# Level-2 counting and ranking, its PSUM banks, and the waits around the level-2 and level-3 pipeline

A Trainium2 kernel in raw Bass, reviewed for correctness before it was run.

## The reference

~~~python
import numpy as np
import jax
import jax.numpy as jnp
def _softmax(x, axis=-1):
    return jax.nn.softmax(x, axis=axis)
def _gelu(x):
    return jax.nn.gelu(x, approximate=True)
def _silu(x):
    return jax.nn.silu(x)
def _sigmoid(x):
    return jax.nn.sigmoid(x)
def _layernorm(x, axis=-1, eps=1e-05):
    m = jnp.mean(x, axis=axis, keepdims=True)
    v = jnp.var(x, axis=axis, keepdims=True)
    return (x - m) / jnp.sqrt(v + eps)
def _scatter_add(tgt, idx, src, axis=0):
    return tgt.at[idx].add(src)
def _segment_sum(src, seg, n):
    return jax.ops.segment_sum(src, seg, n)
kernel_name = 'mk_rec_standalone_d1_rec_r8_3b5bcd'
def setup_inputs(seed: int=0):
    np.random.seed(seed)
    _w = jnp.asarray
    def _rec_inputs():
        import jax
        import jax.numpy as jnp
        _rk = jax.random.key(seed)
        r_user_indices = jax.random.randint(jax.random.fold_in(_rk, 1), (2048,), 0, 1000, jnp.int32)
        return r_user_indices
    r_user_indices = _rec_inputs()
    def _L0_rec_setup():
        import jax, jax.numpy as jnp
        import numpy as np
        U, I, D, L, NNZ = (1000, 2000, 64, 2, 96000)
        N = U + I
        key = jax.random.key(seed)
        ks = jax.random.split(key, 10)
        return {'user_indices': jnp.arange(U, dtype=jnp.int64) if jax.config.jax_enable_x64 else jnp.arange(U, dtype=jnp.int32), 'item_indices': jnp.arange(I, dtype=jnp.int32), 'adj_rows': jax.random.randint(ks[0], (NNZ,), 0, N, dtype=jnp.int32), 'adj_cols': jax.random.randint(ks[1], (NNZ,), 0, N, dtype=jnp.int32), 'adj_vals': jax.random.uniform(ks[2], (NNZ,), dtype=jnp.float32), 'user_emb': 0.1 * jax.random.normal(ks[3], (U, D), dtype=jnp.float32), 'item_emb': 0.1 * jax.random.normal(ks[4], (I, D), dtype=jnp.float32), 'gc_W': 0.05 * jax.random.normal(ks[5], (L, D, D), dtype=jnp.float32), 'gc_b': jnp.zeros((L, D), dtype=jnp.float32), 'bi_W': 0.05 * jax.random.normal(ks[6], (L, D, D), dtype=jnp.float32), 'bi_b': jnp.zeros((L, D), dtype=jnp.float32)}
    _L0_rec_all = _L0_rec_setup()
    _L0_rec_in = {k: v for k, v in _L0_rec_all.items() if k in ('item_indices', 'adj_rows', 'adj_cols', 'adj_vals', 'user_emb', 'item_emb', 'gc_W', 'gc_b', 'bi_W', 'bi_b')}
    del _L0_rec_all
    return {'r_user_indices': r_user_indices, 'L0_rec_item_indices': _L0_rec_in['item_indices'], 'L0_rec_adj_rows': _L0_rec_in['adj_rows'], 'L0_rec_adj_cols': _L0_rec_in['adj_cols'], 'L0_rec_adj_vals': _L0_rec_in['adj_vals'], 'L0_rec_user_emb': _L0_rec_in['user_emb'], 'L0_rec_item_emb': _L0_rec_in['item_emb'], 'L0_rec_gc_W': _L0_rec_in['gc_W'], 'L0_rec_gc_b': _L0_rec_in['gc_b'], 'L0_rec_bi_W': _L0_rec_in['bi_W'], 'L0_rec_bi_b': _L0_rec_in['bi_b']}
def reference(r_user_indices, L0_rec_item_indices, L0_rec_adj_rows, L0_rec_adj_cols, L0_rec_adj_vals, L0_rec_user_emb, L0_rec_item_emb, L0_rec_gc_W, L0_rec_gc_b, L0_rec_bi_W, L0_rec_bi_b):
    import jax
    import jax.numpy as jnp
    def _L0_rec_ref(user_indices, item_indices, adj_rows, adj_cols, adj_vals, user_emb, item_emb, gc_W, gc_b, bi_W, bi_b):
        import jax, jax.numpy as jnp
        import numpy as np
        U, I, D, L, NNZ = (1000, 2000, 64, 2, 96000)
        N = U + I
        ego = jnp.concatenate([user_emb[user_indices], item_emb[item_indices]], axis=0)
        n_nodes = ego.shape[0]
        all_embeddings = [ego]
        n_layers = gc_W.shape[0]
        for l in range(n_layers):
            side = jax.ops.segment_sum(adj_vals[:, None] * ego[adj_cols], adj_rows, num_segments=n_nodes)
            sum_emb = jax.nn.leaky_relu(side @ gc_W[l].T + gc_b[l], negative_slope=0.01)
            bi_emb = jax.nn.leaky_relu(ego * side @ bi_W[l].T + bi_b[l], negative_slope=0.01)
            ego = sum_emb + bi_emb
            all_embeddings.append(ego)
        all_emb = jnp.concatenate(all_embeddings, axis=1)
        n_users = user_indices.shape[0]
        u_g = all_emb[:n_users]
        i_g = all_emb[n_users:]
        scores = u_g @ i_g.T
        return jax.nn.log_softmax(scores, axis=1)
    y = _L0_rec_ref(r_user_indices, L0_rec_item_indices, L0_rec_adj_rows, L0_rec_adj_cols, L0_rec_adj_vals, L0_rec_user_emb, L0_rec_item_emb, L0_rec_gc_W, L0_rec_gc_b, L0_rec_bi_W, L0_rec_bi_b)
    return y
_drawn_inputs = setup_inputs
def setup_inputs(seed=0):
    import zlib
    import numpy as np
    out = dict(_drawn_inputs(seed))
    spreads = {'L0_rec_gc_b': (0.0, 0.1), 'L0_rec_bi_b': (0.0, 0.1)}
    factors = {}
    for name, (base, spread) in spreads.items():
        noise = np.random.default_rng([zlib.crc32(name.encode()), seed]).standard_normal(out[name].shape)
        drawn = base * np.exp(spread * noise) if base else spread * noise
        out[name] = jnp.asarray(drawn.astype(out[name].dtype))
    for name, factor in factors.items():
        out[name] = (out[name] * factor).astype(out[name].dtype)
    return out
~~~

## The kernel before

This version failed with a data race:

~~~text
RaceCondition: Single-core race (core 0)
READ(work_mem) without proper synchronization with prior op WRITE(work_mem) which is DVE instruction #256, but this READ is only synchronized with DVE instructions through #255.
Prior Instruction I-3442 : DVE TensorTensor wait:S[l1_scattered]>=47 out=[dt.bfloat16@work_mem_set+16256:[[37740, 128], [1, 2400]]] in=[dt.bfloat16@iota_b_set+2:[[102, 128], [2, 50], [0, 24], [1, 2]], dt.bfloat16@work_mem_set:[[37740, 128], [0, 50], [1, 48]]] op=AluOpType.is_equal  update:S[l2_bins]++1
Current Instruction I-3443 : DVE TensorTensor out=[dt.bfloat16@work_mem_set+9856:[[37740, 128], [1, 3200]]] in=[dt.bfloat16@work_mem_set+16256:[[37740, 128], [48, 50], [0, 4], [1, 16]], dt.bfloat16@work_mem_set+48:[[37740, 128], [0, 50], [48, 4], [1, 16]]] op=AluOpType.mult 
~~~

Parts that the change does not touch are left out, as marked.

~~~python
from contextlib import ExitStack
import concourse.bass as bass
from concourse import mybir
ALU = mybir.AluOpType
ACT = mybir.ActivationFunctionType
AX = mybir.AxisListType
F32 = mybir.dt.float32
BF16 = mybir.dt.bfloat16
I32 = mybir.dt.int32
U32 = mybir.dt.uint32
I16 = mybir.dt.int16
P = 128
BANK = 512
BATCH = 16
ROUND = 12582912.0
BIG = 8193.0
CB = 125
RB = 60
CHUNK = 500
def build(nc, user_idx, item_idx, adj_rows, adj_cols, adj_vals, user_emb, item_emb,
          gc_W, gc_b, bi_W, bi_b, out):
    NU, NI = user_idx.shape[0], item_idx.shape[0]
    D = user_emb.shape[1]
    L = gc_W.shape[0]
    N = NU + NI
    GRAPH = user_emb.shape[0] + item_emb.shape[0]
    UT = NU // P
    IT = -(-NI // P)
    GT = UT + IT
    LAST = NI - (IT - 1) * P
    NT = -(-N // CB)
    NCOL = NT * CB
    ET = adj_rows.shape[0] // P
    NB1 = GRAPH // CB
    NB2 = GRAPH // RB
    NBATCH = -(-ET // BATCH)
    EP = NBATCH * BATCH
    THIRDS = -(-NBATCH // BATCH)
    SLOTS = THIRDS * BATCH
    GW = 8
    NG = -(-NB2 // GW)
    GROUPS = [(a, min(GW, NB2 - a)) for a in range(0, NB2, GW)]
    THIRD_OF = [min(g // 2, THIRDS - 1) for g in range(NG)]
    SPAN = [(16 * h, (16 if h < THIRDS - 1 else NB2 - 16 * h)) for h in range(THIRDS)]
    PAIRS3 = (NB2 - 16 * (THIRDS - 1)) // 2
    F1 = 5
    F2 = F1 - 1
    PLACE = 64
    SQ = GRAPH // CHUNK
    COUNTS = BANK // 2
    HALF_BANK = GW
    LATE = 3
    HELD = 4
    SPILLED = NB1 - 2 - HELD
    CH = [(a, min(CHUNK, NCOL - a)) for a in range(0, NCOL, CHUNK)]
    NCH = len(CH)
    Q = 4
    QC = NI // Q
    HQ = Q // 2
    TG = 4
    NTG = GT // TG
    NMG = -(-NT // GW)
    OB = 8
    assert 2 * D == P and L == 2 and GRAPH == NB1 * CB == NB2 * RB and N <= OB * BANK
    assert NBATCH % 2 == 1 and NB1 % 2 == 0 and SLOTS > NBATCH and SPILLED % 2 == 0
    with ExitStack() as ctx:
        def sb(name, shape, dt=F32):
            return ctx.enter_context(nc.sbuf_tensor(name, shape, dt))
        def sem(name):
            return ctx.enter_context(nc.semaphore(name))
        class Arena:
            def __init__(self, name, words):
                self.mem, self.at, self.words = sb(name, [P, words]), 0, words
            def take(self, shape, dt=F32):
                n = 1
                for s in shape:
                    n *= s
                w = n if dt in (F32, I32) else -(-n // 2)
                v = self.mem[:, self.at:self.at + w]
                self.at += w
# ... lines 81 to 84 left out
                if len(shape) > 1:
                    v = v.rearrange(f"p ({' '.join(names)}) -> p {' '.join(names)}", **dict(zip(names, shape)))
                return v
            def reuse(self):
                self.at = 0
        ps = ctx.enter_context(nc.psum_tensor("ps", [P, 8, BANK], F32))
        spill = nc.dram_tensor("spilled_blocks", [SPILLED, P, GRAPH], F32, kind="Internal").ap()
        table = nc.dram_tensor("ego_table", [NCOL, D], F32, kind="Internal").ap()
# ... lines 93 to 138 left out
        HB = BATCH // 2
        work_mem = Arena("work_mem", 18870)
        slots1 = work_mem.take([NB1, F1, SLOTS], BF16)
        onehot_slot = work_mem.take([2, HB, P, 2], BF16)
        spread2 = work_mem.take([2, NB2 * F2, BATCH], BF16)
        spread1 = spread2[:, :, 0:NB1 * F1, :]
        bins2 = work_mem.take([2, NB2, SLOTS], BF16)
        slots2 = work_mem.take([2, F2, NB2], BF16)
        place_c = work_mem.take([NB2], I16)
        place_r = work_mem.take([NB2], I16)
        onehot_c = work_mem.take([2, PAIRS3, P, 2], BF16)
        onehot_r = work_mem.take([RB, 2 * PAIRS3], BF16)
        valued = work_mem.take([2, RB, 3, 2 * PAIRS3], BF16)
        matched = work_mem.take([2, BATCH, NB2], BF16)
        bins1 = bins2.rearrange("p a b c -> p (a b c)")[:, 0:2 * NB1 * BATCH].rearrange("p (a b c) -> p a b c", a=2, b=NB1)
        scan1 = work_mem.take([2, NB1, BATCH], BF16)
        work_mem.reuse()
# ... lines 156 to 158 left out
        zb = sb("zb", [P, 2, CHUNK])
        lk = sb("lk", [P, 2, BANK])
        s_iota = zb[:, :, :].rearrange("p a b -> p (a b)")[:, 0:BANK]
        res = work
        junk = held_mem.mem[:, 0:NI // 2].bitcast(BF16)
        names = """idx_loaded w_loaded edges_loaded consts_ready zeroed pool_ready gathered prep_done
            l1_bins rank_rounded l1_rank l1_rank_read l1_slots l1_scattered l1_stored
            tr_ready tr_copied nm_ready nm_copied pads_zeroed
            l2_bins l2_counted l2_count_read l2_rank l2_rank_read l2_slots l2_scattered l2_stored
            l3_places l3_onehot l3_ready l3_built l3_stored lhs_ready side_zeroed side_added
            flag_parts flag_vec flag_sum flag_ready table_written
            s_counted s_staged s_gathered s_scaled s_onehot s_summed s_side
# ... lines 171 to 173 left out
        S = {n: sem(n) for n in names}
        stored_out = [sem("stored_out0"), sem("stored_out1")]
        block_saved = [sem("block_saved0"), sem("block_saved1")]
        NSLOT = 2 + HELD + LATE
        block_back = [sem(f"block_back{i}") for i in range(NSLOT)]
        ORDER = [NB1 - 2, NB1 - 1] + list(range(SPILLED, NB1 - 2)) + list(range(SPILLED))
        NRES = 2 + HELD
        def ring(i):
            s = i % NSLOT
            if s < 2:
                return work[:, s, :]
            if s < NRES:
                return held[:, s - 2, :]
            return late[:, s - NRES, :]
        def side_piece(q):
            return ps[(q % 2) * D:(q % 2) * D + D, q // 2, 0:CHUNK]
        def at(x, k=1):
            return bass.ds(x, k)
        block = ctx.enter_context(nc.Block())
        @block.sync
        def _(sp):
            with nc.allow_non_contiguous_dma("small loads across partitions"):
                sp.dma_start(cols_i[:, :], adj_cols.rearrange("(p t) -> p t", p=P)).then_inc(S["edges_loaded"], 16)
                sp.dma_start(rows_i[:, :], adj_rows.rearrange("(p t) -> p t", p=P)).then_inc(S["edges_loaded"], 16)
                sp.dma_start(vals[:, :], adj_vals.rearrange("(p t) -> p t", p=P)).then_inc(S["edges_loaded"], 16)
                sp.dma_start(idx[:, 0:UT], user_idx.rearrange("(t p) -> p t", p=P)).then_inc(S["idx_loaded"], 16)
                sp.dma_start(idx[:, UT:GT - 1], item_idx[0:(IT - 1) * P].rearrange("(t p) -> p t", p=P)).then_inc(S["idx_loaded"], 16)
                sp.dma_start(idx[0:LAST, GT - 1:GT], item_idx[(IT - 1) * P:NI].rearrange("(p a) -> p a", a=1)).then_inc(S["idx_loaded"], 16)
                sp.wait_ge(S["zeroed"], 1)
# ... lines 203 to 207 left out
            with sp.Fori(0, (SPILLED) // 2) as pair:
                k = 2 * pair
                for j in range(2):
                    sp.wait_ge(S["l3_stored"], k * NG + NG * (j + 1))
                    sp.dma_start(spill[at(k + j), :, :].rearrange("a p c -> p (a c)"), work[:, j, :]).then_inc(block_saved[j], 16)
            for k in range(SPILLED, NB1 - 2):
                sp.wait_ge(S["l3_stored"], NG * (k + 1))
                sp.dma_start(held[:, k - SPILLED, :], work[:, k % 2, :]).then_inc(block_saved[k % 2], 16)
            def bring_back(i):
                if i >= NRES and i < NSLOT:
                    sp.wait_ge(S["l3_built"], NB1 * NG)
                if i >= NSLOT:
                    sp.wait_ge(S["side_added"], NB1 + 1 + i - NSLOT)
# ... lines 221 to 242 left out
            for s in range(2):
                sp.wait_ge(stored_out[s], 16 * (UT // 2))
        @block.gpsimd
        def _(pool):
            ready = S["consts_ready"]
            nc.gpsimd.memset(ones[:, :], 1.0)
            nc.gpsimd.memset(count[:, :], -1.0)
            nc.gpsimd.memset(ident[:, :], 0.0)
            nc.gpsimd.memset(fold[:, :], 0.0)
            nc.gpsimd.memset(s_zero[:, :], 0)
            nc.gpsimd.memset(zeros[:, :], 0.0)
            nc.gpsimd.memset(one_f[:, :], 1.0)
            nc.gpsimd.memset(below[:, :], 1.0 - BIG)
            nc.gpsimd.memset(mask_1[:, :, :], 1.0)
            nc.gpsimd.memset(wblk[:, :, :], 0.0).then_inc(S["zeroed"], 1)
            pool.wait_ge(S["zeroed"], 1)
            nc.gpsimd.memset(mask_1[:, :, 0:1], 0.0)
            nc.gpsimd.affine_select(out=count[:, :], in_=count[:, :], compare_op=ALU.is_ge, fill=0.0,
                                    base=0, pattern=[[-1, P]], channel_multiplier=1)
            nc.gpsimd.iota(iota_b[:, :, :], pattern=[[1, NB2 + 1], [0, 2]], base=0, channel_multiplier=0,
                           allow_small_or_imprecise_dtypes=True)
            nc.gpsimd.iota(iota_1[:, :, :], pattern=[[1, P], [0, 2]], base=int(BIG), channel_multiplier=0,
                           allow_small_or_imprecise_dtypes=True)
            nc.gpsimd.iota(iota_s[:, :, :], pattern=[[1, P + 1], [0, 2]], base=0, channel_multiplier=0,
                           allow_small_or_imprecise_dtypes=True).then_inc(ready, 1)
            pool.wait_ge(ready, 1)
            nc.gpsimd.affine_select(out=count[:, :], in_=count[:, :], compare_op=ALU.not_equal, fill=BIG - 1,
                                    base=0, pattern=[[-1, P]], channel_multiplier=1).then_inc(ready, 1)
            nc.gpsimd.memset(earlier[:, :], 1.0)
            nc.gpsimd.memset(before[:, :], 1.0)
            nc.gpsimd.memset(select[:, :], 0.0)
            nc.gpsimd.affine_select(out=ident[:, :], in_=ident[:, :], compare_op=ALU.not_equal, fill=1.0,
                                    base=0, pattern=[[-1, P]], channel_multiplier=1)
            nc.gpsimd.affine_select(out=fold[:, :], in_=fold[:, :], compare_op=ALU.not_equal, fill=1.0,
                                    base=0, pattern=[[-1, D]], channel_multiplier=1).then_inc(ready, 1)
            pool.wait_ge(ready, 3)
            nc.gpsimd.memset(select[:, SLOTS - 1:SLOTS], 1.0)
            nc.gpsimd.affine_select(out=earlier[:, :], in_=earlier[:, :], compare_op=ALU.is_gt, fill=0.0,
                                    base=0, pattern=[[1, P]], channel_multiplier=-1)
            nc.gpsimd.affine_select(out=before[:, :], in_=before[:, :], compare_op=ALU.is_gt, fill=0.0,
                                    base=0, pattern=[[1, SLOTS]], channel_multiplier=-1).then_inc(ready, 1)
            pool.wait_ge(ready, 4)
            nc.gpsimd.affine_select(out=earlier[:, :], in_=earlier[:, :], compare_op=ALU.not_equal, fill=BIG,
                                    base=0, pattern=[[-1, P]], channel_multiplier=1)
            nc.gpsimd.affine_select(out=fold[:, :], in_=fold[:, :], compare_op=ALU.not_equal, fill=1.0,
                                    base=-D, pattern=[[-1, D]], channel_multiplier=1).then_inc(ready, 1)
            pool.wait_ge(S["idx_loaded"], 48)
            for t in range(GT):
                n = LAST if t == GT - 1 else P
                src = user_emb if t < UT else item_emb
                nc.gpsimd.indirect_dma_start(
                    gath[0:n, t, :], None, src,
                    bass.IndirectOffsetOnAxis(ap=idx[0:n, t:t + 1].bitcast(U32), axis=0)).then_inc(S["gathered"], 16)
            def hand_over(k, j):
                nc.gpsimd.tensor_copy(lhs[0:CB, j, :], ego_nm[0:CB, at(k), :].rearrange("p a d -> p (a d)")).then_inc(S["lhs_ready"], 1)
# ... lines 298 to 305 left out
            def fallback(l):
                if l:
                    pool.wait_ge(S["lk_ready"], l * NCH)
                nc.gpsimd.iota(s_iota, pattern=[[1, BANK]], base=0, channel_multiplier=0,
                               allow_small_or_imprecise_dtypes=True).then_inc(S["s_counted"], 1)
                pool.wait_ge(S["table_written"], 16 * (l + 1))
# ... lines 312 to 324 left out
        def _(pe):
            mm = nc.tensor.matmul
            def rank1_of(m, j):
                pe.wait_ge(S["l1_bins"], 2 * m + 2)
                flat = lambda x: x.rearrange("p b c -> p (b c)")
                if isinstance(m, int):
                    if m >= 2:
                        pe.wait_ge(S["l1_rank_read"], m - 1)
                else:
                    pe.wait_ge(S["l1_rank_read"], m - 1)
                mm(ps[:, 4 + j, 0:NB1 * BATCH], ones[:, :], flat(scan1[:, j]), start=True, stop=False)
                mm(ps[:, 4 + j, 0:NB1 * BATCH], count[:, :], flat(bins1[:, j]), start=False, stop=True).then_inc(S["l1_rank"], 1)
            def scatter1(m, j, first=False):
                pe.wait_ge(S["l1_slots"], m + 1)
                if not first:
                    pe.wait_ge(S["l1_stored"], m - 1)
                for t in range(BATCH):
                    x = mm(ps[:, 6 + j, 0:NB1 * F1], onehot_slot[:, j, t // 2, :, t % 2], spread1[:, j, :, t], start=(t == 0), stop=(t == BATCH - 1))
                x.then_inc(S["l1_scattered"], 1)
            pe.wait_ge(S["consts_ready"], 2)
# ... lines 345 to 360 left out
            for g in range(NTG):
                for i in range(TG):
                    t = g * TG + i
                    n = LAST if t == GT - 1 else P
                    x = nc.tensor.transpose(ps[0:D, g, i * P:i * P + n], gath[0:n, t, :], ident[0:n, 0:n])
                x.then_inc(S["tr_ready"], 1)
# ... lines 367 to 369 left out
                nc.tensor.transpose(ps[:, l, 0:P], wblk[:, l, :], ident[:, :]).then_inc(S["tr_ready"], 1)
            pe.wait_ge(S["tr_copied"], NTG + L)
            for g in range(NMG):
                for i in range(min(GW, NT - g * GW)):
                    a = (g * GW + i) * CB
                    x = nc.tensor.transpose(ps[0:CB, g, i * D:(i + 1) * D], emb01[0:D, a:a + CB], ident[0:D, 0:D])
                x.then_inc(S["nm_ready"], 1)
            pe.wait_ge(S["nm_copied"], NMG)
            def count2_of(c, j, first=False):
                pe.wait_ge(S["l2_bins"], c + 1)
                if not first:
                    pe.wait_ge(S["l2_count_read"], c)
                for t in range(SLOTS):
                    x = mm(ps[0:SLOTS, 3, COUNTS:COUNTS + NB2], select[:, SLOTS - 1 - t:2 * SLOTS - 1 - t], bins2[:, j, :, t],
                           start=(t == 0), stop=(t == SLOTS - 1))
                x.then_inc(S["l2_counted"], 1)
            def rank2_of(c, j, h, first=False):
                if h == 0:
                    pe.wait_ge(S["l2_count_read"], c + 1)
                if not (first and h == 0):
                    pe.wait_ge(S["l2_rank_read"], THIRDS * c + h)
                for b in range(BATCH // HALF_BANK):
                    a = h * BATCH + b * HALF_BANK
                    o = ps[:, 4 + b, 0:NB2 * HALF_BANK].rearrange("p (b c) -> p b c", b=NB2)
                    mm(o, earlier[:, :], bins2[:, j, :, a:a + HALF_BANK], start=True, stop=False)
                    for i in range(HALF_BANK):
                        x = mm(o[:, :, i], before[0:SLOTS, a + i:a + i + 1].to_broadcast([SLOTS, P]), tile_count[0:SLOTS, :],
                               start=False, stop=(i == HALF_BANK - 1), skip_group_check=True)
                x.then_inc(S["l2_rank"], 1)
            def scatter2(c, j, h, first=False):
                pe.wait_ge(S["l2_slots"], THIRDS * c + (h + 1))
                if h == 0 and not first:
                    pe.wait_ge(S["l2_stored"], c)
                w = (j + h) % 2
                for t in range(BATCH):
                    x = mm(ps[:, 3, 0:NB2 * F2], onehot_slot[:, w, t // 2, :, t % 2], spread2[:, w, :, t],
                           start=(h == 0 and t == 0), stop=(h == THIRDS - 1 and t == BATCH - 1))
                x.then_inc(S["l2_scattered"], 1)
            def level3(k, j, g, early):
                a, n = GROUPS[g]
                w = (j + g) % 2
                h = THIRD_OF[g]
                u = (j + h) % 2
                pe.wait_ge(S["l3_ready"], k * THIRDS + (h + 1))
                if not (early and g < 2):
                    pe.wait_ge(S["l3_stored"], k * NG + (g - 1))
                for b in range(n):
                    i = a + b - SPAN[h][0]
                    for v in range(3):
                        x = mm(ps[:, 6 + w, b * RB:(b + 1) * RB], onehot_c[:, u, i // 2, :, i % 2], valued[:, u, :, v, i],
                               start=(v == 0), stop=(v == 2))
                x.then_inc(S["l3_built"], 1)
            def add_side(k, j):
                pe.wait_ge(S["l3_stored"], (k + 1) * NG)
                pe.wait_ge(S["lhs_ready"], k + 1)
                for q in range(SQ):
                    x = mm(side_piece(q), lhs[0:CB, j, :], work[0:CB, j, q * CHUNK:(q + 1) * CHUNK],
                           start=False, stop=True, skip_group_check=True)
                x.then_inc(S["side_added"], 1)
            def step(c, j, l2=True, l3=True, add=True, first=False, more=True):
                if l2:
                    rank2_of(c, j, 0, first)
                if add:
                    add_side(c - 2, j)
                for h in range(THIRDS):
                    if l2 and h + 1 < THIRDS:
                        rank2_of(c, j, h + 1, first)
                    if l2 and more and h == THIRDS - 1:
                        count2_of(c + 1, 1 - j)
                    if l3:
                        for g in range(NG):
                            if THIRD_OF[g] == h:
                                level3(c - 1, 1 - j, g, isinstance(c, int) and c == 1)
                    if l2:
                        scatter2(c, j, h, first)
            count2_of(0, 0, first=True)
            for q in range(SQ):
                mm(side_piece(q), zeros[:, 0:D], zeros[:, 0:CHUNK], start=True, stop=True)
            step(0, 0, l3=False, add=False, first=True)
            step(1, 1, add=False)
            with pe.Fori(1, (NB1 - 2) // 2) as pair:
                c = 2 * pair
                step(c, 0)
                step(c + 1, 1)
            step(NB1 - 2, 0)
            step(NB1 - 1, 1, more=False)
            step(NB1, 0, l2=False)
            pe.wait_ge(S["flag_vec"], 1)
            pe.wait_ge(S["l2_rank_read"], NB1 * THIRDS)
            mm(ps[0:1, 4, 0:1], over[:, 2:3], one_f[:, :], start=True, stop=True).then_inc(S["flag_sum"], 1)
            step(NB1 + 1, 1, l2=False, l3=False)
            pe.wait_ge(S["flag_ready"], 1)
            overflow = pe.value_load(flag[0:1, 0:1])
            def fallback(l):
                pe.wait_ge(S["side_ready"], (l + 1) * SQ)
                def add_tile(t, first):
                    for b in range(OB):
                        pe.wait_ge(S["s_onehot"], t * OB + (l * ET * OB + b + 1))
                        if b == 0:
                            pe.wait_ge(S["s_scaled"], t + (l * ET + 1))
                        mm(ps[0:D, b, :], s_gv[:, :], lk[:, b % 2, :], start=first, stop=True,
                           skip_group_check=True).then_inc(S["s_summed"], 1)
                add_tile(0, True)
                with pe.Fori(1, ET) as t:
                    add_tile(t, False)
                pe.wait_ge(S["s_side"], l + 1)
            for l in range(L):
                if l:
# ... lines 478 to 481 left out
                    for q in range(SQ):
                        mm(side_piece(q), zeros[:, 0:D], zeros[:, 0:CHUNK], start=True, stop=True)
                    for i, k in enumerate(ORDER):
                        if i >= NRES:
                            pe.wait_ge(block_back[i % NSLOT], 16 * (i // NSLOT + (i % NSLOT >= NRES)))
                        for q in range(SQ):
                            x = mm(side_piece(q), ego_nm[0:CB, k, :], ring(i)[0:CB, q * CHUNK:(q + 1) * CHUNK],
                                   start=False, stop=True, skip_group_check=True)
                        x.then_inc(S["side_added"], 1)
                with pe.If(overflow):
                    fallback(l)
                def z_of(k):
# ... lines 494 to 496 left out
                    if n >= 2:
                        pe.wait_ge(S["zb_ready"], n - 1)
                    mm(ps[:, 4 + k % 2, 0:w], wT[:, l, :], stack[:, a:a + w], start=True, stop=True).then_inc(S["z_ready"], 1)
                pe.wait_ge(S["side_ready"], (l + 1) * SQ)
                z_of(0)
                z_of(1)
                for k, (a, w) in enumerate(CH):
                    n = l * NCH + k
                    pe.wait_ge(S["lk_ready"], n + 1)
                    if n >= 2:
                        pe.wait_ge(S["e_copied"], n - 1)
                    mm(ps[0:D, 6 + k % 2, 0:w], fold[:, :], lk[:, k % 2, 0:w], start=True, stop=True).then_inc(S["e_ready"], 1)
                    if l == 0:
                        if k >= 2:
# ... lines 511 to 529 left out
        def _(dve):
# ... lines 531 to 575 left out
            def batch_step(m, j, first=False, last=False):
                read_rank(m, j)
                if not last:
                    bins_of(m + 1, 1 - j)
                if not first:
                    dve.wait_ge(S["l1_scattered"], m - 1)
                times_fields(spread1[:, j], bins1[:, j], NB1, pay[:, :, batch(m)], F1)
                if not last:
                    scan_of(m + 1, 1 - j)
                dve.wait_ge(S["l1_rank_read"], m + 1)
                slot_onehot(j, rank1[:, batch(m)], iota_1[:, :, :]).then_inc(S["l1_slots"], 1)
            def slot_onehot(w, rank, iota):
                o = [P, HB, P, 2]
                return v.tensor_tensor(onehot_slot[:, w], along(iota, o, 1), along(paired(rank), o, 2), ALU.is_equal)
            def times_fields(out, bins, nb, fields, nf):
                o = [P, nb, nf, BATCH]
# ... lines 592 to 601 left out
            dve.wait_ge(S["consts_ready"], 5)
            dve.wait_ge(S["l1_stored"], NBATCH)
            dve.wait_ge(S["l1_scattered"], NBATCH)
            def col_bin(c, f):
                return slots1[:, bass.ds(c, 1), f, :].rearrange("p a c -> p (a c)")
            def bins2_of(c, j):
                v.tensor_tensor(paired(bins2[:, j]), along(iota_b[:, 1:NB2 + 1, :], [P, NB2, SLOTS // 2, 2], 2),
                                along(paired(col_bin(c, 0)), [P, NB2, SLOTS // 2, 2], 1), ALU.is_equal).then_inc(S["l2_bins"], 1)
            def spread_of(c, j, h, first):
                w = (j + h) % 2
                if not (first and h < 2):
                    dve.wait_ge(S["l2_scattered"], c * THIRDS + (h - 1))
                s = slice(h * BATCH, (h + 1) * BATCH)
                fields = slots1[:, bass.ds(c, 1), 1:F1, s].rearrange("p a f c -> p (a f) c")
                times_fields(spread2[:, w], bins2[:, j, :, s], NB2, fields, F2)
            def slots2_of(c, j, h):
                w = (j + h) % 2
                dve.wait_ge(S["l2_rank_read"], c * THIRDS + (h + 1))
                r = rank2[:, bass.ds(c, 1), h * BATCH:(h + 1) * BATCH].rearrange("p a c -> p (a c)")
                v.tensor_copy(r, rk[:, w, :]).then_inc(S["rank_rounded"], 1)
                dve.wait_ge(S["rank_rounded"], c * THIRDS + (h + 1))
                slot_onehot(w, r, iota_s[:, 1:P + 1, :]).then_inc(S["l2_slots"], 1)
            def places_of(k, j):
                dve.wait_ge(S["l2_stored"], k + 1)
                bits = slots2[:, j, 0, :].bitcast(I16)
                v.tensor_scalar(place_c, bits, P - 1, None, ALU.bitwise_and)
                v.tensor_scalar(place_r, bits, 7, None, ALU.logical_shift_right).then_inc(S["l3_places"], 1)
            def level3(k, j, h, early):
                a, n = SPAN[h]
                u = (j + h) % 2
                if h == 0:
                    places_of(k, j)
                if not (early and h < 2):
                    dve.wait_ge(S["l3_built"], k * NG + (4 - NG, 0, 2)[h])
                s, t = slice(a, a + n), slice(0, n // 2)
                if h == 0:
                    dve.wait_ge(S["l3_places"], k + 1)
                if not (early and h == 0):
                    dve.wait_ge(S["l3_ready"], k * THIRDS + h)
                v.tensor_tensor(paired(onehot_r[:, :, 0:n]), along(iota_s[:, PLACE:PLACE + RB, :], [P, RB, n // 2, 2], 2),
                                along(paired(place_r[:, s]), [P, RB, n // 2, 2], 1), ALU.is_equal).then_inc(S["l3_onehot"], 1)
                v.tensor_tensor(onehot_c[:, u, t], along(iota_s[:, 0:P, :], [P, n // 2, P, 2], 1),
                                along(paired(place_c[:, s]), [P, n // 2, P, 2], 2), ALU.is_equal)
                dve.wait_ge(S["l3_onehot"], k * THIRDS + (h + 1))
                o = [P, RB, 3, n]
                v.tensor_tensor(valued[:, u, :, :, 0:n], along(onehot_r[:, :, 0:n], o, 2),
                                along(slots2[:, j, 1:F2, s], o, 1), ALU.mult).then_inc(S["l3_ready"], 1)
            def step(c, j, l2=True, l3=True, first=False, early=False, more=True):
                if l2:
                    spread_of(c, j, 0, first)
                for h in range(THIRDS):
                    if l2 and more and h == THIRDS - 1:
                        bins2_of(c + 1, 1 - j)
                    if l3:
                        level3(c - 1, 1 - j, h, early)
                    if l2:
                        if h + 1 < THIRDS:
                            spread_of(c, j, h + 1, first)
# ... lines 660 to 674 left out
            dve.wait_ge(parts, 1)
            v.tensor_scalar(worst[:, 0:1], worst[:, 0:1], 1.0 - BIG, None, ALU.add).then_inc(parts, 1)
            dve.wait_ge(parts, 2)
            v.tensor_tensor(over[:, 0:1], worst[:, 0:1], worst[:, 1:2], ALU.max)
# ... lines 679 to 689 left out
            def fallback(l):
# ... lines 691 to 694 left out
                def products(t, first):
# ... lines 696 to 699 left out
                    for b in range(OB):
                        if not (first and b < 2):
                            dve.wait_ge(S["s_summed"], t * OB + (l * ET * OB + b - 1))
                        v.tensor_scalar(lk[:, b % 2, :], s_iota, s_rv[:, 0:1], -float(b * BANK), ALU.subtract, ALU.is_equal).then_inc(S["s_onehot"], 1)
                    dve.wait_ge(S["s_summed"], t * OB + (l * ET * OB + OB))
                dve.wait_ge(S["s_counted"], l + 1)
# ... lines 706 to 712 left out
            for l in range(L):
# ... lines 714 to 729 left out
                def leaky(k):
# ... lines 731 to 733 left out
                    if k >= 2:
                        dve.wait_ge(S["e_ready" if l else "nm2_ready"], n - 1)
                    v.scalar_tensor_tensor(out=lk[:, k % 2, 0:w], in0=zb[:, k % 2, 0:w], scalar=0.01, in1=zb[:, k % 2, 0:w],
                                           op0=ALU.mult, op1=ALU.max).then_inc(S["lk_ready"], 1)
# ... lines 738 to 770 left out
        def _(act):
            def copy(o, i):
                return nc.scalar.activation(o, i, ACT.Copy)
            nc.scalar.preload_act_table_set("natural_log_exp_and_others")
            act.wait_ge(S["pads_zeroed"], 1)
            def store1(m, j):
                act.wait_ge(S["l1_scattered"], m + 1)
                copy(slots1[:, :, :, bass.ds(m, 1)].rearrange("p b f a -> p (b f a)"), ps[:, 6 + j, 0:NB1 * F1]).then_inc(S["l1_stored"], 1)
            with act.Fori(0, (NBATCH - 1) // 2) as pair:
                m = 2 * pair
# ... lines 781 to 783 left out
            for g in range(NTG):
                act.wait_ge(S["tr_ready"], g + 1)
                w = min(TG * P, N - g * TG * P)
                copy(emb01[0:D, g * TG * P:g * TG * P + w], ps[0:D, g, 0:w]).then_inc(S["tr_copied"], 1)
            for l in range(L):
                act.wait_ge(S["tr_ready"], NTG + l + 1)
                copy(wT[:, l, :], ps[:, l, 0:P]).then_inc(S["tr_copied"], 1)
            for g in range(NMG):
                act.wait_ge(S["nm_ready"], g + 1)
                n = min(GW, NT - g * GW)
                copy(ego_nm[0:CB, g * GW:g * GW + n, :], ps[0:CB, g, 0:n * D].rearrange("p (t d) -> p t d", d=D)).then_inc(S["nm_copied"], 1)
            def store3(k, j, g, early):
                a, n = GROUPS[g]
                act.wait_ge(S["l3_built"], k * NG + (g + 1))
                if g == 0 and not early:
                    act.wait_ge(S["side_added"], k - 1)
                    act.wait_ge(block_saved[j], (k - j) * 8)
                copy(work[:, j, a * RB:(a + n) * RB], ps[:, 6 + (j + g) % 2, 0:n * RB]).then_inc(S["l3_stored"], 1)
            def store2(c, j, early):
                act.wait_ge(S["l2_scattered"], c * THIRDS + THIRDS)
                if not early:
                    act.wait_ge(S["l3_ready"], (c - 1) * THIRDS)
                copy(slots2[:, j], ps[:, 3, 0:NB2 * F2].rearrange("p (b f) -> p f b", f=F2)).then_inc(S["l2_stored"], 1)
            def read_ranks(c, j, h, first=False):
                w = (j + h) % 2
                act.wait_ge(S["l2_rank"], c * THIRDS + (h + 1))
                if not (first and h < 2):
                    act.wait_ge(S["rank_rounded"], c * THIRDS + (h - 1))
                    act.wait_ge(S["l2_rank_read"], c * THIRDS + (h - 1))
                for t in range(BATCH):
                    b, i = t // HALF_BANK, t % HALF_BANK
                    x = nc.scalar.activation(matched[:, w, t, :], ps[:, 4 + b, 0:NB2 * HALF_BANK].rearrange("p (b c) -> p b c", c=HALF_BANK)[:, :, i],
                                             ACT.Relu, bias=below[:, :], accum_out=rk[:, w, t:t + 1])
                x.then_inc(S["l2_rank_read"], 1)
            def read_counts(c):
                act.wait_ge(S["l2_counted"], c + 1)
                copy(tile_count[0:SLOTS, :], ps[0:SLOTS, 3, COUNTS:COUNTS + NB2]).then_inc(S["l2_count_read"], 1)
            def step(c, j, l2=True, l3=True, early3=False, early2=False, first=False, more=True):
                if l2:
                    read_ranks(c, j, 0, first)
                for h in range(THIRDS):
                    if l2 and h + 1 < THIRDS:
                        read_ranks(c, j, h + 1, first)
                    if l2 and more and h == THIRDS - 1:
                        read_counts(c + 1)
                    if l3:
                        for g in range(NG):
                            if THIRD_OF[g] == h:
                                store3(c - 1, 1 - j, g, early3)
                if l2:
                    store2(c, j, early2)
            act.wait_ge(S["consts_ready"], 5)
# ... lines 836 to 844 left out
            step(NB1 - 2, 0)
            step(NB1 - 1, 1, more=False)
            step(NB1, 0, l2=False)
            for l in range(L):
                act.wait_ge(S["side_added"], NB1 * (l + 1))
                if l:
                    act.wait_ge(S["z_ready"], l * NCH)
                for q in range(1, SQ, 2):
                    copy(stack[0:D, q * CHUNK:(q + 1) * CHUNK], side_piece(q)).then_inc(S["side_ready"], 1)
                def add_bias(k):
                    n = l * NCH + k
# ... lines 856 to 862 left out
                for k, (a, w) in enumerate(CH):
                    act.wait_ge(S["e_ready"], l * NCH + k + 1)
                    new = emb2[0:D, a:a + w] if l else emb01[D:P, a:a + w]
                    copy(new, ps[0:D, 6 + k % 2, 0:w]).then_inc(S["e_copied"], 1)
                    if k + 2 < NCH:
                        add_bias(k + 2)
                if l == 0:
                    act.wait_ge(S["e_copied"], NCH)
                    copy(emb2[0:D, :], emb01[D:P, :]).then_inc(S["emb1_copied"], 1)
            act.wait_ge(S["z_ready"], L * NCH)
            for ut in range(UT):
# ... lines 874 to 887 left out
_INS = ["r_user_indices", "L0_rec_item_indices", "L0_rec_adj_rows", "L0_rec_adj_cols", "L0_rec_adj_vals",
        "L0_rec_user_emb", "L0_rec_item_emb", "L0_rec_gc_W", "L0_rec_gc_b", "L0_rec_bi_W", "L0_rec_bi_b"]
def kernel(**inputs):
# ... lines 891 to 895 left out
    for name in _INS:
        a = np.ascontiguousarray(inputs[name])
        arrays[f"in_{name}"] = a
        args.append(nc.dram_tensor(f"in_{name}", a.shape, mybir.dt.from_np(a.dtype), kind="ExternalInput").ap())
    shape = (inputs["r_user_indices"].shape[0], inputs["L0_rec_item_indices"].shape[0])
    args.append(nc.dram_tensor("out_scores", shape, F32, kind="ExternalOutput").ap())
# ... lines 902 to 905 left out
~~~

## The change

The change orders the level-2 bin masks before the product that reads them. It moves the per-tile counts out of the bank that holds the level-2 scatter and into bank 6, which they share with the level-3 groups. The level-3 groups get a fixed bank per group, with waits that fit the new sharing. The rank constants become 8192 on the diagonal and -8191 as bias, so the large number is exact in bf16 and a matched entry still yields rank plus one.

~~~diff
--- before.py
+++ after.py
@@ -46,9 +46,8 @@
     F1 = 5
     F2 = F1 - 1
     PLACE = 64
     SQ = GRAPH // CHUNK
-    COUNTS = BANK // 2
     HALF_BANK = GW
     LATE = 3
     HELD = 4
     SPILLED = NB1 - 2 - HELD
@@ -186,8 +185,10 @@
                 return held[:, s - 2, :]
             return late[:, s - NRES, :]
         def side_piece(q):
             return ps[(q % 2) * D:(q % 2) * D + D, q // 2, 0:CHUNK]
+        def group_bank(g):
+            return (g + (g >= 4)) % 2
         def at(x, k=1):
             return bass.ds(x, k)
         block = ctx.enter_context(nc.Block())
         @block.sync
@@ -251,9 +252,9 @@
             nc.gpsimd.memset(fold[:, :], 0.0)
             nc.gpsimd.memset(s_zero[:, :], 0)
             nc.gpsimd.memset(zeros[:, :], 0.0)
             nc.gpsimd.memset(one_f[:, :], 1.0)
-            nc.gpsimd.memset(below[:, :], 1.0 - BIG)
+            nc.gpsimd.memset(below[:, :], 2.0 - BIG)
             nc.gpsimd.memset(mask_1[:, :, :], 1.0)
             nc.gpsimd.memset(wblk[:, :, :], 0.0).then_inc(S["zeroed"], 1)
             pool.wait_ge(S["zeroed"], 1)
             nc.gpsimd.memset(mask_1[:, :, 0:1], 0.0)
@@ -281,9 +282,9 @@
                                     base=0, pattern=[[1, P]], channel_multiplier=-1)
             nc.gpsimd.affine_select(out=before[:, :], in_=before[:, :], compare_op=ALU.is_gt, fill=0.0,
                                     base=0, pattern=[[1, SLOTS]], channel_multiplier=-1).then_inc(ready, 1)
             pool.wait_ge(ready, 4)
-            nc.gpsimd.affine_select(out=earlier[:, :], in_=earlier[:, :], compare_op=ALU.not_equal, fill=BIG,
+            nc.gpsimd.affine_select(out=earlier[:, :], in_=earlier[:, :], compare_op=ALU.not_equal, fill=BIG - 1,
                                     base=0, pattern=[[-1, P]], channel_multiplier=1)
             nc.gpsimd.affine_select(out=fold[:, :], in_=fold[:, :], compare_op=ALU.not_equal, fill=1.0,
                                     base=-D, pattern=[[-1, D]], channel_multiplier=1).then_inc(ready, 1)
             pool.wait_ge(S["idx_loaded"], 48)
@@ -378,10 +379,12 @@
             def count2_of(c, j, first=False):
                 pe.wait_ge(S["l2_bins"], c + 1)
                 if not first:
                     pe.wait_ge(S["l2_count_read"], c)
+                    if not isinstance(c, int) or c >= 2:
+                        pe.wait_ge(S["l3_stored"], (c - 2) * NG + 3)
                 for t in range(SLOTS):
-                    x = mm(ps[0:SLOTS, 3, COUNTS:COUNTS + NB2], select[:, SLOTS - 1 - t:2 * SLOTS - 1 - t], bins2[:, j, :, t],
+                    x = mm(ps[0:SLOTS, 6, 0:NB2], select[:, SLOTS - 1 - t:2 * SLOTS - 1 - t], bins2[:, j, :, t],
                            start=(t == 0), stop=(t == SLOTS - 1))
                 x.then_inc(S["l2_counted"], 1)
             def rank2_of(c, j, h, first=False):
                 if h == 0:
@@ -390,12 +393,12 @@
                     pe.wait_ge(S["l2_rank_read"], THIRDS * c + h)
                 for b in range(BATCH // HALF_BANK):
                     a = h * BATCH + b * HALF_BANK
                     o = ps[:, 4 + b, 0:NB2 * HALF_BANK].rearrange("p (b c) -> p b c", b=NB2)
-                    mm(o, earlier[:, :], bins2[:, j, :, a:a + HALF_BANK], start=True, stop=False)
+                    mm(o, earlier[:, :], bins2[:, j, :, a:a + HALF_BANK], start=True, stop=True)
                     for i in range(HALF_BANK):
                         x = mm(o[:, :, i], before[0:SLOTS, a + i:a + i + 1].to_broadcast([SLOTS, P]), tile_count[0:SLOTS, :],
-                               start=False, stop=(i == HALF_BANK - 1), skip_group_check=True)
+                               start=False, stop=True, skip_group_check=True)
                 x.then_inc(S["l2_rank"], 1)
             def scatter2(c, j, h, first=False):
                 pe.wait_ge(S["l2_slots"], THIRDS * c + (h + 1))
                 if h == 0 and not first:
@@ -404,16 +407,18 @@
                 for t in range(BATCH):
                     x = mm(ps[:, 3, 0:NB2 * F2], onehot_slot[:, w, t // 2, :, t % 2], spread2[:, w, :, t],
                            start=(h == 0 and t == 0), stop=(h == THIRDS - 1 and t == BATCH - 1))
                 x.then_inc(S["l2_scattered"], 1)
-            def level3(k, j, g, early):
+            def level3(k, j, g, early, more):
                 a, n = GROUPS[g]
-                w = (j + g) % 2
+                w = group_bank(g)
                 h = THIRD_OF[g]
                 u = (j + h) % 2
                 pe.wait_ge(S["l3_ready"], k * THIRDS + (h + 1))
                 if not (early and g < 2):
-                    pe.wait_ge(S["l3_stored"], k * NG + (g - 1))
+                    pe.wait_ge(S["l3_stored"], k * NG + (g if g == 4 else g - 1))
+                if g == 5 and more:
+                    pe.wait_ge(S["l2_count_read"], k + 3)
                 for b in range(n):
                     i = a + b - SPAN[h][0]
                     for v in range(3):
                         x = mm(ps[:, 6 + w, b * RB:(b + 1) * RB], onehot_c[:, u, i // 2, :, i % 2], valued[:, u, :, v, i],
@@ -438,9 +443,9 @@
                         count2_of(c + 1, 1 - j)
                     if l3:
                         for g in range(NG):
                             if THIRD_OF[g] == h:
-                                level3(c - 1, 1 - j, g, isinstance(c, int) and c == 1)
+                                level3(c - 1, 1 - j, g, isinstance(c, int) and c == 1, l2 and more)
                     if l2:
                         scatter2(c, j, h, first)
             count2_of(0, 0, first=True)
             for q in range(SQ):
@@ -610,8 +615,10 @@
             def spread_of(c, j, h, first):
                 w = (j + h) % 2
                 if not (first and h < 2):
                     dve.wait_ge(S["l2_scattered"], c * THIRDS + (h - 1))
+                if h == 0:
+                    dve.wait_ge(S["l2_bins"], c + 1)
                 s = slice(h * BATCH, (h + 1) * BATCH)
                 fields = slots1[:, bass.ds(c, 1), 1:F1, s].rearrange("p a f c -> p (a f) c")
                 times_fields(spread2[:, w], bins2[:, j, :, s], NB2, fields, F2)
             def slots2_of(c, j, h):
@@ -797,9 +804,9 @@
                 act.wait_ge(S["l3_built"], k * NG + (g + 1))
                 if g == 0 and not early:
                     act.wait_ge(S["side_added"], k - 1)
                     act.wait_ge(block_saved[j], (k - j) * 8)
-                copy(work[:, j, a * RB:(a + n) * RB], ps[:, 6 + (j + g) % 2, 0:n * RB]).then_inc(S["l3_stored"], 1)
+                copy(work[:, j, a * RB:(a + n) * RB], ps[:, 6 + group_bank(g), 0:n * RB]).then_inc(S["l3_stored"], 1)
             def store2(c, j, early):
                 act.wait_ge(S["l2_scattered"], c * THIRDS + THIRDS)
                 if not early:
                     act.wait_ge(S["l3_ready"], (c - 1) * THIRDS)
@@ -816,9 +823,9 @@
                                              ACT.Relu, bias=below[:, :], accum_out=rk[:, w, t:t + 1])
                 x.then_inc(S["l2_rank_read"], 1)
             def read_counts(c):
                 act.wait_ge(S["l2_counted"], c + 1)
-                copy(tile_count[0:SLOTS, :], ps[0:SLOTS, 3, COUNTS:COUNTS + NB2]).then_inc(S["l2_count_read"], 1)
+                copy(tile_count[0:SLOTS, :], ps[0:SLOTS, 6, 0:NB2]).then_inc(S["l2_count_read"], 1)
             def step(c, j, l2=True, l3=True, early3=False, early2=False, first=False, more=True):
                 if l2:
                     read_ranks(c, j, 0, first)
                 for h in range(THIRDS):
~~~

## The check

The check is the build for the chip, then a run in the instruction-level simulator with its race detector on. The run must end, and the outputs must be finite and agree with the reference within bounds. The ways it can end:

A. it passes
B. a data race: two accesses to the same memory (SBUF, PSUM or DRAM) that nothing orders, a PSUM bank conflict among them
C. a semaphore race: a wait that different increments can meet, or an increment or clear that is not ordered with a wait and can change what the wait sees
D. deadlock or hang: instructions wait on each other for ever, whether the build finds the cycle, the simulator stops, or the run times out
E. NaN or inf turns up in an output or on the way
F. wrong values: finite, but they differ from the reference by more than the check allows
G. a read of memory that was never written or still holds another tile's data, or an access out of bounds
H. the build refuses the kernel: no space, an operand or instruction that the hardware rules do not allow, or a check of the builder such as low-precision accumulation
I. the chip stops the program with an error

## The review, before the run

Sizes: NB1=24, NB2=50, THIRDS=3, SLOTS=48, NG=7, THIRD_OF=[0,0,1,1,2,2,2].

**Reported race.** `bins2_of` increments `l2_bins` once per c, in order. `spread_of` now waits `l2_bins >= c + 1` at h=0. Thirds 1 and 2 follow on the same engine. Rewriting `bins2[:, 1-j]` in step c comes after `slots2_of(c, j, 1)` waited `l2_rank_read >= 3c+2`. That follows every PE read for c-1, and `scatter2(c-1, ·, 2)` orders the DVE reads too. Safe.

**Bank 6/7, level 3 against itself.** `group_bank` gives 0,1,0,1,1,0,1. Needed against waited `l3_stored`:
- g0 needs g5 of k-1, and waits 7k-1.
- g1 needs g6 of k-1, and waits 7k.
- g2 waits 7k+1 and g3 waits 7k+2, for g0 and g1.
- g4 shares bank 7 with g3, so it needs 7k+4; the special case gives that.
- g5 needs g2 (7k+3) and waits 7k+4.
- g6 needs g4 and waits 7k+5.

ACT reads with the same `group_bank(g)`. Safe.

**Bank 6, counts against groups.** In step c, `count2_of(c+1)` follows g2 and g3 of k=c-1. It waits `(c-2)*NG+3` in its own c, which is 7(c-1)+3, so g2 is stored. g5 then waits `l2_count_read >= k+3`, which is `read_counts(c+1)`. The early g0 of k=0 has no `l3_stored` wait, but `rank2_of(1, 1, 0)` before it waits `l2_count_read >= 2`. At c=23 `more` is false and at c=24 `l2` is false, so no count is missing: the 24th read belongs to count 23, in step 22. Safe.

**Deadlock.** PE order in a step: rank 0, add, rank 1, g0, g1, scatter 0, rank 2, g2, g3, scatter 1, count, g4 to g6, scatter 2. ACT order: ranks 0 and 1, g0, g1, rank 2, g2, g3, `read_counts`, g4 to g6, `store2`. Each new wait on PE names something ACT does earlier or next, whose input PE has already issued. DVE issues `bins2_of(c+1)` before level 3's last third, so the count is fed. No cycle found.

**Written bits.** The Trainium skill's PSUM page says a starting matmul clears the bits of the whole bank in the quadrants it writes. A count in bank 3 between thirds would have broken the scatter sum. Bank 3 now holds only `scatter2`, which starts once per c and waits `l2_stored >= c`. In bank 6 each count and each level-3 block finishes before the next start. Rank banks 4 and 5 start once over 400 columns, then add strided columns whose bits are set; `stop=True` does not end accumulation on the chip.

**Numerics.** `earlier` multiplies bf16 masks, and 8193 is not a bf16 number while 8192 is. Matched: 8192 + rank - 8191 = rank + 1, matching `iota_s[:, 1:P + 1, :]`. Unmatched entries stay far below zero and Relu drops them. `below` must be fp32, since -8191 is not exact in bf16; its declaration is not shown, but the helper's default is F32. Mean load is about 80 per level-2 bin against 128 slots, so the fallback should not run.

**Same-engine hazards.** `rk` and `matched` are guarded by `rank_rounded` and `l2_rank_read`. `onehot_r` is guarded by `l3_ready`, and `onehot_c` and `valued` by `l3_built`. `place_c` is rewritten after `l2_stored >= k+1`, which implies `slots2_of(k, ·, 2)`, later than its last reader. `tile_count` is rewritten only after `l2_counted`, past rank 2 of the previous c. Safe.

**Build.** The moved output is 48 partitions by 50 columns in one bank. The new symbolic waits look like existing ones.

Least trust: the omitted code after level 3 (flag, layer transforms, score output). The earlier run stopped at the first level-2 product, so that run says nothing about it. The visible parts of it are guarded in the same style.

Chances: A 0.64, B 0.14, C 0.02, D 0.04, E 0.02, F 0.09, G 0.02, H 0.02, I 0.01.

Forecast: A.

## The result

The version passed the check.

## Why

The reported race is closed by one line. Its offsets count out to c=0, h=0: I-3442 writes `bins2[:, 0]` at 16256, and I-3443 reads it to fill `spread2[:, 0]` at 9856. `spread_of` now holds `dve.wait_ge(S["l2_bins"], c + 1)` at h=0. In the code shown, only `bins2_of` increments that semaphore, once per c, and thirds 1 and 2 follow the same wait. The old wait on `l2_scattered` is skipped for `first and h < 2`, so it could not have covered the bins of c=0. A wait for `c` would have left the same gap.

Banks 6 and 7 hold the level-3 groups. `group_bank` sends g0, g2 and g5 to bank 6, and g1, g3, g4 and g6 to bank 7. With plain `g % 2`, g6 and the next g0 would share bank 6, while g0 waits only for `7k-1`, which is g5. The shift moves the one adjacent same-bank pair to g3 and g4, and `(g if g == 4 else g - 1)` makes g4 wait `7k+4`. The general `g - 1` would have let PE write bank 7 while ACT still had to read g3. Both engines use `group_bank(g)`.

The counts share bank 6. `count2_of(c + 1)` waits `l3_stored` at `7(c-1)+3`, so g0 and g2 of k=c-1 have been read. g5 waits `l2_count_read >= k + 3`, which is the count issued just before it. A wait for `k + 2` would have been met by the previous count. The `more` argument matters: at c=23, k+3 is 25, but only counts 0 to 23 exist. Without the gate PE would wait for ever.

The very first count reuses the bank that level 1 scattered into. `dve.wait_ge(S["l1_stored"], NBATCH)` stands before the level-2 bins, and the count waits for `l2_bins`, so ACT's reads of that scatter are finished. Between the two, the transposes into `ps[0:D, g, ...]` for g up to 7 use bank 6 as well, and PE waits for `tr_copied` at `NTG + L` after them.

Bank 3 now belongs to `scatter2` alone during this phase. In the old layout a count started in bank 3 after thirds 0 and 1. By the PSUM page of the Trainium skill, a 48-partition start clears the written bits on partitions 0 to 63. Third 2 would then have overwritten the partial sums there. This is reasoned, not run: the earlier run stopped at the race.

The rank constants agree: 8192 + rank - 8191 is rank + 1, and `iota_s[:, 1:P + 1, :]` holds 1 to 128. The bf16 spacing at 8192 is 64, so 8193 would become 8192. With the old bias of -8192, rank 0 would then give 0 and match no slot. That slip needs a bf16 `earlier`, whose declaration is left out; the new diagonal value is exact in either dtype. `below` must keep -8191 exactly, and the correct output fits that.

No run has only some of the edits, so the evidence does not show which ones besides the wait were needed. It also does not show whether the old `stop` flags would have been accepted. The flag, layer and score code is partly left out, and for it only the passing run speaks.

## On a chip

The race detector orders accesses by the kernel's own semaphores, and those carry over to a chip; speed and the accuracy of the activation tables there are not shown by this run. The Trainium skill's PSUM page says a bank collision on the chip raises an error and returns wrong data, while a wrongly cleared written bit raises none, so a chip run should compare values as well as status. This rests on that page and the code; no chip run is shown.

## The review in hindsight

The forecast was right. What decided it was listing the users of banks 6 and 7 per group and comparing needed with waited `l3_stored` values, including the special case "g4 shares bank 7 with g3, so it needs 7k+4". The second deciding step was counting `l2_count_read` against `k + 3` at the last trips, where an ungated wait would have hung.

There is one real gap. The review checked counts against level-3 groups in bank 6, but not the first count against the level-1 scatter, which writes `ps[:, 6 + j, ...]` and is read by `store1`. It also left out the transposes into `ps[0:D, g, ...]`, which reach bank 6 at g=6. The moved buffer had new predecessors there. The chains exist: PE's wait on `tr_copied` for the transposes, and for the scatter `dve.wait_ge(S["l1_stored"], NBATCH)`, then the bins, then `pe.wait_ge(S["l2_bins"], c + 1)`. The conclusion was sound, but this place was left open.

The remark on `place_c` also depends on where `slots2_of` is called within the step, which lies in left-out lines.

## What to carry to other kernels

When a result moves to another PSUM bank, list every user of the new bank in program order, the previous phase included, and compare the semaphore value each one needs with the value it waits for. With an odd number of groups and a fixed choice between two banks per group, some neighbours share a bank, counting the last group and the next round's first as neighbours; find each such pair and check that the later one's wait covers the read of the earlier one. A wait added inside a pipelined step must be counted in the last trips too, where the increment it needs may no longer be issued. Two instructions in a row on the Vector engine still need a semaphore when the second reads what the first wrote, as the earlier run showed.
